# A change to a kernel

A Trainium2 kernel in Tile. Each change is traced through the code before it is run; then its result is given, and at the end why.

## The inputs

The reference program's inputs, by name, type and shape:

~~~text
x: float32 [4, 128, 64, 64]
L0_conv_Wq: float32 [128, 128]
L0_conv_bq: float32 [128]
L0_conv_Wk: float32 [128, 128]
L0_conv_bk: float32 [128]
L0_conv_Wv: float32 [128, 128]
L0_conv_bv: float32 [128]
L1_conv_weightsxx: float32 [64, 64, 5]
L1_conv_weightsidentity: float32 [64, 64, 6]
L1_conv_XhatXhat: float32 [128, 128, 5, 5]
L1_conv_identity: float32 [128, 128, 1, 1]
L1_conv_indsxx: int32 [5, 5]
L1_conv_indsidentity: int32 [5, 5]
L2_conv_Wx: float32 [128, 128]
L2_conv_bx: float32 [128]
L2_conv_Wp: float32 [128, 128]
L2_conv_bp: float32 [128]
L2_conv_f_conv_w: float32 [64, 4]
L2_conv_f_conv_b: float32 [64]
L2_conv_f_Wd: float32 [64, 64]
L2_conv_f_bd: float32 [64]
L2_conv_f_WB: float32 [64, 64]
L2_conv_f_WC: float32 [64, 64]
L2_conv_f_Alog: float32 [64, 64]
L2_conv_f_D: float32 [64]
L2_conv_r_conv_w: float32 [64, 4]
L2_conv_r_conv_b: float32 [64]
L2_conv_r_Wd: float32 [64, 64]
L2_conv_r_bd: float32 [64]
L2_conv_r_WB: float32 [64, 64]
L2_conv_r_WC: float32 [64, 64]
L2_conv_r_Alog: float32 [64, 64]
L2_conv_r_D: float32 [64]
L3_conv_offset_w1: float32 [128, 128, 3, 3]
L3_conv_offset_b1: float32 [128]
L3_conv_offset_w2: float32 [18, 128, 1, 1]
L3_conv_offset_b2: float32 [18]
L3_conv_main_w: float32 [128, 128, 3, 3]
L3_conv_main_b: float32 [128]
~~~

## The kernel

This version passes the check below. Parts that the changes do not touch are left out, as marked.

~~~python
from contextlib import ExitStack
from itertools import chain
import concourse.bass as bass
import concourse.tile as tile
from concourse import mybir
from concourse._compat import with_exitstack
from concourse.masks import make_identity
F32 = mybir.dt.float32
I32 = mybir.dt.int32
AF = mybir.ActivationFunctionType
ALU = mybir.AluOpType
AX = mybir.AxisListType
PSUM = bass.MemoryType.PSUM
DRAM = bass.MemoryType.DRAM
P = 128
GROUPS = 32
GN_EPS = 1e-5
CH = 1024
MM = 512
HALF = P // 2
PAD = 2
Z_LOW, Z_HIGH = 1e-25, 1e25
PRODUCT, HOP, PACE = 0.86, 1.8, 3.4
BQ, BK, BX, BP, CONVB, BD, DSKIP, MAINB, CONVW, ALOG = 0, 1, 2, 3, 4, 5, 6, 7, 8, 12
# ... lines 25 to 41 left out
):
    nc = tc.nc
    B, C, H, W = x.shape
    L = H * W
    NCH = L // CH
    NST = vecs.shape[1] - ALOG
    KC = 4
    SG, NI = 32, P // 32
    NTAP = xhat.shape[1]
    HP, WP = H + 2 * PAD, W + 2 * PAD
    NJT = L // P
    NM = L // MM
    TPM = MM // P
    RPM = MM // W
    scale = float(C) ** -0.5
    xf = x.rearrange("b c h w -> b c (h w)")
    of = out.rearrange("b c h w -> b c (h w)")
    const = ctx.enter_context(tc.tile_pool(name="const", bufs=1))
    small = ctx.enter_context(tc.tile_pool(name="small", bufs=2))
    dram = ctx.enter_context(tc.tile_pool(name="dram", bufs=2, space=DRAM))
    ps = ctx.enter_context(tc.tile_pool(name="ps", bufs=1, space=PSUM))
    pools = {}
    def bank(tag, name):
        return ps.tile([P, MM], F32, tag=tag, name=name)
    vec = const.tile([P, ALOG + NST], F32, name="vec")
    nc.scalar.dma_start(vec, vecs)
    wm = const.tile([P, 5, C], F32, name="wm")
    nc.scalar.dma_start(wm, mats)
    wback = const.tile([P, 2, C], F32, name="wback")
# ... lines 71 to 73 left out
    m3 = const.tile([P, main_w.shape[1], C], F32, name="m3")
    nc.scalar.dma_start(m3, main_w)
    ident = const.tile([P, P], F32, name="ident")
    make_identity(nc, ident)
    ones = const.tile([P, P], F32, name="ones")
    nc.gpsimd.memset(ones, 1.0)
    mhalf = const.tile([P, 1], F32, name="mhalf")
    nc.gpsimd.memset(mhalf, -0.5)
    gsz = C // GROUPS
    gmat = const.tile([P, GROUPS, gsz], F32, name="gmat")
# ... lines 84 to 92 left out
    gflat = gmat.rearrange("p g s -> p (g s)")
    def col(i):
        return vec[:, i : i + 1]
    ssm_sb = const.tile([P, 3, HALF], F32, name="ssm_sb")
    nc.scalar.dma_start(ssm_sb, ssm)
    bdiag = const.tile([P, 3, C], F32, name="bdiag")
# ... lines 99 to 102 left out
    NK, NQ = P // SG, NST // NI
    a_neg = const.tile([P, NK * NQ], F32, name="a_neg")
    with tc.tile_pool(name="rates", bufs=1) as tmp:
        every = tmp.tile([P, NK, NQ, NI], F32, name="every")
# ... lines 107 to 112 left out
        mine = tmp.tile([P, NI], F32, name="mine")
# ... lines 114 to 122 left out
    sel = const.tile([P, SG], F32, name="sel")
    nc.vector.tensor_scalar(sel, gmat[:, :, 0], float(gsz), None, ALU.mult)
    skip = const.tile([P, P], F32, name="skip")
    nc.vector.tensor_scalar(skip, ident, col(DSKIP), None, ALU.mult)
    wqk = const.tile([P, C], F32, name="wqk")
    bqk = const.tile([P, 1], F32, name="bqk")
    bv_c = const.tile([P, 1], F32, name="bv_c")
    nc.scalar.dma_start(bv_c, bv.rearrange("o c -> c o"))
    with tc.tile_pool(name="qk", bufs=1) as tmp:
        wt = tmp.tile([P, 2, C], F32, name="wt")
# ... lines 133 to 142 left out
    zall = const.tile([P, B * NJT], F32, name="zall")
    zsel = const.tile([P, 1], F32, name="zsel")
    nc.vector.tensor_reduce(zsel, ident[:, 0:P:32], AX.X, ALU.add)
    wtap = const.tile([P, KC, C], F32, name="wtap")
    edge = const.tile([P, KC - 1], F32, name="edge")
    cbias = const.tile([P, 1], F32, name="cbias")
# ... lines 149 to 161 left out
    cw = const.tile([P, NTAP, C], F32, name="cw")
    def build_conv_weights(tmp):
        xx_sb = tmp.tile([P, NTAP, C], F32, name="xx_sb")
        nc.sync.dma_start(xx_sb, xhat)
        id_sb = tmp.tile([P, C], F32, name="id_sb")
        nc.sync.dma_start(id_sb, identity)
        picked = tmp.tile([P, 2, NTAP, C // 2], F32, name="picked")
        for n, (which, table, inds) in enumerate((("xx", wxx, indsxx), ("id", wid, indsid))):
            nr, oc = table.shape[1], table.shape[2]
            acc = picked[:, n]
            one = cw.rearrange("p k c -> p (k c)")[:, : NTAP * oc]
            one = one.rearrange("p (k o) -> p k o", o=oc)
            tab = tmp.tile([P, nr, oc], F32, name=f"tab{which}")
            nc.sync.dma_start(tab, table)
            ii = tmp.tile([P, NTAP], I32, name=f"ii{which}")
            nc.sync.dma_start(ii, inds.to_broadcast([P, NTAP]))
            fi = tmp.tile([P, NTAP], F32, name=f"fi{which}")
            nc.vector.tensor_copy(fi, ii)
            ng = tmp.tile([P, NTAP], F32, name=f"ng{which}")
            nc.vector.tensor_scalar(ng, fi, 0.0, float(nr), ALU.is_lt, ALU.mult)
            nc.vector.tensor_tensor(fi, fi, ng, ALU.add)
            nc.vector.tensor_scalar(fi, fi, 0.0, float(nr - 1), ALU.max, ALU.min)
            for r in range(nr):
                hit = tmp.tile([P, NTAP], F32, name=f"hit{which}{r}")
                nc.vector.tensor_scalar(hit, fi, float(r), None, ALU.is_equal)
                hit_b = hit.unsqueeze(2).to_broadcast([P, NTAP, oc])
                tab_b = tab[:, r : r + 1, :].to_broadcast([P, NTAP, oc])
                if r == 0:
                    nc.vector.tensor_tensor(acc, tab_b, hit_b, ALU.mult)
                else:
                    nc.vector.tensor_tensor(one, tab_b, hit_b, ALU.mult)
                    nc.vector.tensor_tensor(acc, acc, one, ALU.add)
                yield HOP
        for t in range(2):
            def every(ap):
                return ap.rearrange("p k (o t) -> p k o t", t=2)[:, :, :, t]
            idb = id_sb.rearrange("p (o t) -> p o t", t=2)[:, :, t].unsqueeze(1)
            idb = idb.to_broadcast([P, NTAP, C // 2])
            nc.vector.tensor_tensor(every(xx_sb), every(xx_sb), picked[:, 0], ALU.mult)
            nc.vector.tensor_tensor(every(cw), picked[:, 1], idb, ALU.mult)
            yield HOP
        nc.vector.tensor_tensor(cw, cw, xx_sb, ALU.add)
    ASIZE, VSIZE = (H + 4) * (W + 4), (H + 2) * (W + 2)
    NRING = 8
    def stats_tile(name):
        return small.tile([P, NM, 6], F32, tag="gn_st", name=f"st_{name}")
    def group_norm(st, name):
        mv = small.tile([P, 2], F32, tag="gn_mv", name=f"mv_{name}")
        nc.vector.bn_aggr(mv, st.rearrange("p a b -> p (a b)"))
        yield HOP
        pm = bank("s", f"pm_{name}")
        nc.tensor.matmul(pm[:, 0:1], gflat, mv[:, 0:1], start=True, stop=True)
        gm = small.tile([P, 1], F32, tag="gn_gm", name=f"gm_{name}")
        nc.vector.tensor_copy(gm, pm[:, 0:1])
        d = small.tile([P, 1], F32, tag="gn_d", name=f"d_{name}")
        nc.vector.tensor_tensor(d, mv[:, 0:1], gm, ALU.subtract)
        v = small.tile([P, 1], F32, tag="gn_v", name=f"v_{name}")
        nc.vector.scalar_tensor_tensor(v, d, d, mv[:, 1:2], ALU.mult, ALU.add)
        yield HOP
        pv = bank("z", f"pv_{name}")
        nc.tensor.matmul(pv[:, 0:1], gflat, v, start=True, stop=True)
        ve = small.tile([P, 1], F32, tag="gn_ve", name=f"ve_{name}")
        nc.vector.tensor_scalar(ve, pv[:, 0:1], GN_EPS, None, ALU.add)
        rs = small.tile([P, 1], F32, tag="gn_rs", name=f"rs_{name}")
        nc.gpsimd.tensor_tensor(rs, ve, mhalf, ALU.pow)
        yield HOP
        return gm, rs
    def attention_start(b, xs, xn):
        st = stats_tile(f"a{b}")
        for i in range(NM):
            nc.vector.bn_stats(st[:, i, :], xs[:, bass.ts(i, MM)])
            yield PRODUCT
        gm, rs = yield from group_norm(st, f"a{b}")
        for i in range(4):
            cut = bass.ts(i, L // 4)
            nc.vector.tensor_scalar(xn[:, cut], xs[:, cut], gm, rs, ALU.subtract, ALU.mult)
            yield 0.3
    def attention(b, xs, xn, st, safe):
        v = pools["big"].tile([P, VSIZE], F32, tag="V", name=f"v_{b}")
# ... lines 241 to 250 left out
        ring = pools["big"].tile([P, NRING, MM], F32, tag="xt", name=f"pt_{b}")
        later = {}
        rq, acc, zp, mb = {}, {}, {}, {}
        N = NM * NJT
        def after(u, n, f, *args):
            later.setdefault(u + n, []).append((f, args))
        def queries(blk):
            pr = bank("s", f"pr_{b}_{blk}")
            nc.tensor.matmul(pr, wqk, xn[:, bass.ts(blk, MM)], start=True, stop=True)
            rq[blk] = pools["bg"].tile([P, MM], F32, tag="r", name=f"r_{b}_{blk}")
            nc.scalar.activation(rq[blk], pr, AF.Identity, bias=bqk)
        def row_max(blk):
            part = small.tile([P, TPM, NM], F32, tag="part", name=f"part_{b}_{blk}")
# ... lines 264 to 271 left out
            m = small.tile([P, TPM], F32, tag="rmax", name=f"rmax_{b}_{blk}")
# ... lines 273 to 275 left out
            mb[blk] = pools["bg"].tile([P, MM], F32, tag="w", bufs=4, name=f"mb_{b}_{blk}")
            nc.scalar.copy(mb[blk], pb)
        def spread(dst, cols):
            for t in range(TPM):
                nc.tensor.matmul(
                    dst[:, bass.ts(t, P)], cols[:, t : t + 1].to_broadcast([P, P]), ident,
                    start=True, stop=True,
                )
        def scores(u):
            blk, j = divmod(u, NJT)
            sc = bank("s", f"sc_{b}_{u}")
            nc.tensor.matmul(sc, xn[:, bass.ts(j, P)], rq[blk], start=True, stop=True)
            pt = ring[:, u % NRING, :]
            if safe:
                nc.vector.tensor_tensor(pt, sc, mb[blk], ALU.subtract)
                nc.scalar.activation(pt, pt, AF.Exp)
            else:
                nc.scalar.activation(pt, sc, AF.Exp)
        def values(u):
            blk, j = divmod(u, NJT)
            if j == 0:
                acc[blk] = bank("a", f"acc_{b}_{blk}")
            nc.tensor.matmul(
                acc[blk], v[:, j, :], ring[:, u % NRING, :], start=j == 0, stop=j == NJT - 1
            )
        def sums(u):
            blk, j = divmod(u, NJT)
            if j == 3:
                zp[blk] = bank("z", f"zp_{b}_{blk}")
            for g in range(4):
                nc.tensor.matmul(
                    zp[blk][g * 32 : (g + 1) * 32, :], ones[:, :32],
                    ring[:, (u - 3 + g) % NRING, :], start=j == 3, stop=j == NJT - 1,
                    tile_position=(0, g * 32), skip_group_check=True,
                )
        state = {}
        def evict(blk):
            raw = pools["bg"].tile([P, MM], F32, tag="raw", bufs=1, name=f"raw_{b}_{blk}")
            nc.scalar.copy(raw, acc.pop(blk))
            zs = pools["bg"].tile([P, MM], F32, tag="zs", bufs=1, name=f"zs_{b}_{blk}")
            nc.scalar.copy(zs, zp.pop(blk))
            state[blk] = raw, zs
        def turn(blk):
            raw, zs = state[blk]
            pz = bank("z", f"pz_{b}_{blk}")
            for t in range(TPM):
                nc.tensor.matmul(
                    pz[:, t : t + 1], zs[:, bass.ts(t, P)], zsel, start=True, stop=True
                )
            z = zall[:, b * NJT + blk * TPM : b * NJT + (blk + 1) * TPM]
            nc.vector.tensor_copy(z, pz[:, :TPM])
            zr = small.tile([P, TPM], F32, tag="zr", name=f"zr_{b}_{blk}")
            nc.vector.reciprocal(zr, z)
            state[blk] = raw, zr
        def settle(blk):
            raw, zr = state.pop(blk)
            pb = bank("z", f"pzb_{b}_{blk}")
            spread(pb, zr)
            cut = bass.ts(blk, MM)
            nc.vector.tensor_tensor(raw, raw, pb, ALU.mult)
            nc.vector.scalar_tensor_tensor(xs[:, cut], raw, bv_c, xs[:, cut], ALU.add, ALU.add)
            nc.vector.bn_stats(st[:, blk, :], xs[:, cut])
        queries(0)
        for u in range(N + 7):
# ... lines 340 to 362 left out
            for f, args in later.pop(u, ()):
                f(*args)
                cost += PRODUCT
            yield cost or HOP
    def conv(b, xs, tag, st, weights, k, finish, name):
        pad = k // 2
        hp, wp = H + 2 * pad, W + 2 * pad
        size = {"A": ASIZE, "V": VSIZE}[tag]
        xp = pools["big"].tile([P, size], F32, tag=tag, name=f"xp{name}_{b}")
        xp = xp[:, : hp * wp].rearrange("p (h w) -> p h w", w=wp)
        nc.gpsimd.memset(xp[:, :pad, :], 0.0)
        nc.gpsimd.memset(xp[:, hp - pad :, :], 0.0)
        nc.gpsimd.memset(xp[:, pad : hp - pad, :pad], 0.0)
        nc.gpsimd.memset(xp[:, pad : hp - pad, wp - pad :], 0.0)
        gm, rs = yield from group_norm(st, f"{name}{b}")
        xh = xs.rearrange("p (h w) -> p h w", w=W)
        for i in range(4):
            h0, h1 = i * H // 4, (i + 1) * H // 4
            nc.vector.tensor_scalar(
                xp[:, pad + h0 : pad + h1, pad : pad + W], xh[:, h0:h1, :], gm, rs,
                ALU.subtract, ALU.mult,
            )
        done = None
        for i in range(NM):
            acc = bank("saz"[i % 3], f"pc{name}_{b}_{i}")
            for t in range(k * k):
                dy, dx = divmod(t, k)
                y = i * RPM + dy
                nc.tensor.matmul(
                    acc.rearrange("p (r w) -> p r w", w=W), weights[:, t, :],
                    xp[:, y : y + RPM, dx : dx + W], start=t == 0, stop=t == k * k - 1,
                )
                if t == 2 and done is not None:
                    finish(*done)
                if t % 3 == 2:
                    yield 3 * PRODUCT
            yield (k * k % 3) * PRODUCT
            done = i, acc
        yield HOP
        finish(*done)
    def scan_prep(b, xs, st, mats4):
        bc, dd, dxd, xcd, xsd = mats4
        pad = KC - 1
        xn = pools["big"].tile([P, VSIZE], F32, tag="V", name=f"xn2_{b}")
        nc.gpsimd.memset(xn[:, :pad], 0.0)
        nc.gpsimd.memset(xn[:, pad + L : 2 * pad + L], 0.0)
        gm, rs = yield from group_norm(st, f"s{b}")
        for i in range(4):
            cut = slice(i * L // 4, (i + 1) * L // 4)
            to = slice(pad + cut.start, pad + cut.stop)
            nc.vector.tensor_scalar(xn[:, to], xs[:, cut], gm, rs, ALU.subtract, ALU.mult)
        nc.sync.dma_start(xsd, xs)
        xc = pools["big"].tile([P, ASIZE], F32, tag="A", name=f"xc_{b}")[:, :L]
        for i in range(NM):
            pt = bank("saz"[i % 3], f"pt_{b}_{i}")
            t = i * MM
            for k in range(KC):
# ... lines 420 to 434 left out
        for c in range(NCH):
            nc.sync.dma_start(xcd[c], xc[:, bass.ts(c, CH)])
        yield HOP
        delta = pools["big"].tile([P, L], F32, tag="xt", name=f"delta_{b}")
        e = pools["big"].tile([P, L], F32, tag="xf", name=f"e_{b}")
        u1 = pools["big"].tile([P, VSIZE], F32, tag="V", name=f"u1_{b}")[:, :L]
        for i in range(NM):
            cut = bass.ts(i, MM)
            pz = bank("saz"[3 * i % 3], f"pz_{b}_{i}")
            nc.tensor.matmul(pz, bdiag[:, 0, :], xc[:, cut], start=True, stop=True)
            nc.vector.tensor_scalar(delta[:, cut], pz, col(BD), 0.0, ALU.add, ALU.max)
            nc.scalar.activation(e[:, cut], pz, AF.Abs, bias=col(BD))
            nc.scalar.activation(e[:, cut], e[:, cut], AF.Exp, scale=-1.0)
            nc.vector.tensor_scalar(u1[:, cut], e[:, cut], 1.0, None, ALU.add)
            nc.vector.scalar_tensor_tensor(
                e[:, cut], u1[:, cut], 1.0, e[:, cut], ALU.subtract, ALU.subtract
            )
            for m in range(2):
                pb = bank("az"[m], f"pbc{m}_{b}_{i}")
                nc.tensor.matmul(pb, bdiag[:, 1 + m, :], xc[:, cut], start=True, stop=True)
                bs = pools["bg"].tile([P, MM], F32, tag="w", bufs=4, name=f"bs{m}_{b}_{i}")
                nc.scalar.copy(bs, pb)
                c, h = divmod(i, CH // MM)
                nc.sync.dma_start(bc[m][c][:, bass.ts(h, MM)], bs)
            yield 4 * PRODUCT
        for i in range(2):
            cut = bass.ts(i, L // 2)
            nc.scalar.activation(u1[:, cut], u1[:, cut], AF.Ln)
        yield HOP
        for c in range(NCH):
            cut = bass.ts(c, CH)
            nc.vector.tensor_tensor(u1[:, cut], u1[:, cut], e[:, cut], ALU.subtract)
            nc.vector.tensor_tensor(delta[:, cut], delta[:, cut], u1[:, cut], ALU.add)
            nc.sync.dma_start(dd[c], delta[:, cut])
            nc.vector.tensor_tensor(e[:, cut], delta[:, cut], xc[:, cut], ALU.mult)
            nc.sync.dma_start(dxd[c], e[:, cut])
            yield HOP
    def scan_core(b, mats4, ynd):
        (bmat, cmat), dd, dxd, xcd, _ = mats4
        KG = NK // 2
        ticks = [
            (c, d, q, g)
            for c in range(NCH) for d in range(2) for q in range(NQ) for g in range(KG)
        ]
        rows, rep, exps, dbs, hcs, hold, yacc, xcs = {}, {}, {}, {}, {}, {}, {}, {}
        last = small.tile([P, NK * NQ], F32, tag="last", name=f"last_{b}")
        def to_pool(i):
            return i % 3 == 2
        def at(i):
            c, d, q, g = ticks[i]
            n = (d * KG + g) * NQ + q
            return slice(n, n + 1)
        def load(i):
            c, d, q, g = ticks[i]
            if q == 0:
                for name, src in (("de", dd), ("dx", dxd)):
                    t = pools["rep"].tile([P, CH], F32, tag=name, name=f"{name}_{b}_{c}_{d}_{g}")
                    k = d * KG + g
                    src = src[c, k * SG : (k + 1) * SG].unsqueeze(1)
                    nc.sync.dma_start(t, src.to_broadcast([SG, NI, CH]))
                    rep[name, c, d, g] = t
            if g == 0:
                for name, src in (("b", bmat), ("c", cmat)):
                    t = pools["rows"].tile([P, CH], F32, tag=name, name=f"{name}r_{b}_{c}_{d}_{q}")
                    n = d * NST + q * NI
                    nc.sync.dma_start(t, src[c, n : n + NI].unsqueeze(0).to_broadcast([SG, NI, CH]))
                    rows[name, c, d, q] = t
            if d == 0 and q == NQ - 2 and g == 0:
                xcs[c] = pools["rows"].tile([P, CH], F32, tag="xc", bufs=1, name=f"xcr_{b}_{c}")
                nc.sync.dma_start(xcs[c], xcd[c])
        def decay(i, h):
            c, d, q, g = ticks[i]
            if h == 0:
                exps[i] = ps.tile([P, CH], F32, tag="da", bufs=2, name=f"da_{b}_{i}")
            cut = bass.ts(h, MM)
            nc.scalar.activation(
                exps[i][:, cut], rep["de", c, d, g][:, cut], AF.Exp, scale=a_neg[:, at(i)]
            )
        def drive(i):
            c, d, q, g = ticks[i]
            dbs[i] = pools["rows"].tile([P, CH], F32, tag="db", name=f"db_{b}_{i}")
            nc.gpsimd.tensor_tensor(dbs[i], rep["dx", c, d, g], rows["b", c, d, q], ALU.mult)
        def recur(i):
            c, d, q, g = ticks[i]
            hc = pools["hc"].tile([P, CH], F32, tag="hc", name=f"hc_{b}_{i}")
            da = exps.pop(i)
            h = hc if to_pool(i) else da
            nc.vector.tensor_tensor_scan(
                h, da, dbs.pop(i), 0.0 if c == 0 else last[:, at(i)], ALU.mult, ALU.add
            )
            if not to_pool(i):
                nc.vector.tensor_tensor(hc, h, rows["c", c, d, q], ALU.mult)
            hcs[i], hold[i] = hc, h
        def keep(i):
            h = hold.pop(i)
            if ticks[i][0] + 1 < NCH:
                nc.scalar.copy(last[:, at(i)], h[:, CH - 1 : CH])
        def weigh(i):
            c, d, q, g = ticks[i]
            if to_pool(i):
                nc.gpsimd.tensor_tensor(hcs[i], hcs[i], rows["c", c, d, q], ALU.mult)
        def collect(i):
            c, d, q, g = ticks[i]
            if g + 1 < KG:
                return
            if q == 0:
                yacc[0] = bank("y", f"y_{b}_{c}_{d}")
            y = yacc[0]
            for h in range(CH // MM):
                for gg in range(KG):
                    r = h * HALF + gg * SG
                    nc.tensor.matmul(
                        y[r : r + SG, :], sel, hcs[i - KG + 1 + gg][:, bass.ts(h, MM)],
                        start=q == 0, stop=False, tile_position=(0, r), skip_group_check=True,
                    )
            for gg in range(KG):
                del hcs[i - KG + 1 + gg]
            if q + 1 < NQ:
                return
            for h in range(CH // MM):
                r = slice(h * HALF, (h + 1) * HALF)
                nc.tensor.matmul(
                    y[r, :], skip[:, d * HALF : (d + 1) * HALF], xcs[c][:, bass.ts(h, MM)],
                    start=False, stop=True, tile_position=(0, h * HALF), skip_group_check=True,
                )
            ys = pools["bg"].tile([P, MM], F32, tag="ys", name=f"ys_{b}_{c}_{d}")
            nc.scalar.copy(ys if d == 0 else ys[:, ::-1], y)
            for h in range(CH // MM):
                r = slice(h * HALF, (h + 1) * HALF)
                m = c * (CH // MM) + h
                nc.sync.dma_start(ynd[m if d == 0 else NM - 1 - m][r, :], ys[r, :])
        n = len(ticks)
        def do(step, i, *args):
            if 0 <= i < n:
                step(i, *args)
        for i in range(-6, n + 4):
            do(load, i + 6)
            do(drive, i + 2)
            do(keep, i - 1)
            do(decay, i + 1, 0)
            do(recur, i)
            do(weigh, i - 1)
            do(collect, i - 3)
            yield
            do(decay, i + 1, 1)
            yield
    def scan_end(b, xs, st, ynd):
        for i in range(NM):
            yt = pools["bg"].tile([P, MM], F32, tag="w", bufs=4, name=f"yt_{b}_{i}")
            nc.sync.dma_start(yt, ynd[i])
            cut = bass.ts(i, MM)
            po = bank("saz"[i % 3], f"po_{b}_{i}")
            nc.tensor.matmul(po, wback[:, i % 2, :], yt, start=True, stop=True)
            nc.vector.scalar_tensor_tensor(
                xs[:, cut], po, col(BP), xs[:, cut], ALU.add, ALU.add
            )
            nc.vector.bn_stats(st[:, i, :], xs[:, cut])
            yield PRODUCT
    def program(safe):
        mats4, ynds = {}, {}
        def front(b):
            xs = pools["big"].tile([P, L], F32, tag="xf", name=f"x_{b}")
            for c in range(NCH):
                nc.sync.dma_start(xs[:, bass.ts(c, CH)], xf[b][:, bass.ts(c, CH)])
            xn = pools["big"].tile([P, ASIZE], F32, tag="A", name=f"xn0_{b}")[:, :L]
            def rest():
                st = stats_tile(f"e{b}")
                yield from attention(b, xs, xn, st, safe)
                st2 = stats_tile(f"s{b}")
                def add(i, acc):
                    cut = bass.ts(i, MM)
                    nc.vector.tensor_tensor(xs[:, cut], acc, xs[:, cut], ALU.add)
                    nc.vector.bn_stats(st2[:, i, :], xs[:, cut])
                yield from conv(b, xs, "A", st, cw, 5, add, "e")
                def mat(name):
                    return dram.tile([NCH, P, CH], F32, tag=name, name=f"{name}_{b}")
                mats4[b] = (
                    [mat("bm"), mat("cm")], mat("dd"), mat("dxd"), mat("xcd"),
                    dram.tile([P, L], F32, tag="xsd", name=f"xsd_{b}"),
                )
                ynds[b] = dram.tile([NM, P, MM], F32, tag="ynd", name=f"ynd_{b}")
                yield from scan_prep(b, xs, st2, mats4[b])
            return attention_start(b, xs, xn), rest()
        def back(b):
            xs = pools["big"].tile([P, L], F32, tag="xt", name=f"xt_{b}")
            nc.sync.dma_start(xs, mats4[b][4])
            st = stats_tile(f"m{b}")
            yield from scan_end(b, xs, st, ynds[b])
            def put(i, acc):
                cut = bass.ts(i, MM)
                nc.vector.scalar_tensor_tensor(
                    xs[:, cut], acc, col(MAINB), xs[:, cut], ALU.add, ALU.add
                )
                nc.sync.dma_start(of[b][:, cut], xs[:, cut])
            yield from conv(b, xs, "V", st, m3, 3, put, "m")
        def both(*gens):
            gens = list(gens)
            while gens:
                for g in list(gens):
                    cost = next(g, None)
                    if cost is None:
                        gens.remove(g)
                    else:
                        yield cost
        def drain(gen):
            for _ in gen:
                pass
        with ExitStack() as es, tc.manual_schedule():
            pools["big"] = es.enter_context(tc.tile_pool(name=f"big{safe}", bufs=1))
            pools["bg"] = es.enter_context(tc.tile_pool(name=f"bg{safe}", bufs=2))
            start, rest = front(0)
            if not safe:
                with tc.tile_pool(name="tables", bufs=1) as tmp:
                    drain(start)
                    for _ in build_conv_weights(tmp):
                        next(rest)
            else:
                drain(start)
            pools["rep"] = es.enter_context(tc.tile_pool(name=f"rep{safe}", bufs=3))
            pools["rows"] = es.enter_context(tc.tile_pool(name=f"rows{safe}", bufs=3))
            pools["hc"] = es.enter_context(tc.tile_pool(name=f"hc{safe}", bufs=6))
            drain(rest)
            for b in range(B):
                work = iter(())
                if b > 0:
                    work = back(b - 1)
                if b + 1 < B:
                    start, rest = front(b + 1)
                    work = chain(both(work, start), rest)
                credit = 0.0
                for _ in scan_core(b, mats4[b], ynds[b]):
                    credit = min(credit + PACE / 2, PACE)
                    while credit > 0:
                        credit -= next(work, PACE)
                drain(work)
            drain(back(B - 1))
    program(False)
    fit = small.tile([P, B * NJT], F32, tag="fit", bufs=1, name="fit")
    nc.vector.tensor_scalar(fit, zall, Z_LOW, None, ALU.is_ge)
    low = small.tile([P, B * NJT], F32, tag="low", bufs=1, name="low")
    nc.vector.tensor_scalar(low, zall, Z_HIGH, None, ALU.is_le)
    nc.vector.tensor_tensor(fit, fit, low, ALU.mult)
    fits = small.tile([P, 1], F32, tag="fits", bufs=1, name="fits")
    nc.vector.tensor_reduce(fits, fit, AX.X, ALU.add)
    out_of_range = small.tile([P, 1], I32, tag="oor", bufs=1, name="out_of_range")
# ... lines 680 to 685 left out
def _arrays(i):
    import numpy as np
    l0, l1, l2, l3 = ("L0_conv_", "L1_conv_", "L2_conv_", "L3_conv_")
    def both(name):
        return np.concatenate([np.asarray(i[f"{l2}f_{name}"]), np.asarray(i[f"{l2}r_{name}"])])
    def c_of(a):
        return np.asarray(a).reshape(P, -1)
# ... lines 693 to 695 left out
    def radial(a):
        return np.repeat(np.asarray(a).transpose(1, 2, 0), 2, axis=0)
    def taps(a):
        a = np.asarray(a)
        return a.transpose(1, 2, 3, 0).reshape(a.shape[1], -1, a.shape[0])
# ... lines 701 to 715 left out
def kernel(**inputs):
# ... lines 717 to 721 left out
    args = [
        nc.dram_tensor(k, v.shape, mybir.dt.from_np(v.dtype), kind="ExternalInput").ap()
# ... lines 724 to 726 left out
    args.append(nc.dram_tensor("out_0_dram", shape, F32, kind="ExternalOutput").ap())
# ... lines 728 to 732 left out
~~~

## The check

Each version is built for the chip and then run in the instruction-level simulator with its race detector on. The run must end, and the outputs must be finite and agree with the reference within bounds. A version can fail by a data race, a semaphore race, a deadlock, NaN or inf, wrong values, a read of memory that it has not written, or a refusal by the build. The simulator fills memory that was never written with NaN and refuses most reads of bytes that still belong to an earlier tile. Tile gives a tile its slot at its first write; tiles of one tag take their slots in the order in which the code first writes them, while other ready work may be reordered; a deadlock over slots is found when the kernel is built.

## Change 1, to the kernel above

~~~diff
--- before.py
+++ after.py
@@ -20,7 +20,7 @@
 HALF = P // 2
 PAD = 2
 Z_LOW, Z_HIGH = 1e-25, 1e25
-PRODUCT, HOP, PACE = 0.86, 1.8, 3.4
+PRODUCT, HOP, ENDPACE, SPARE, AHEAD = 0.86, 1.8, 1.6, 16, 4
 BQ, BK, BX, BP, CONVB, BD, DSKIP, MAINB, CONVW, ALOG = 0, 1, 2, 3, 4, 5, 6, 7, 8, 12
 @with_exitstack
 def conv_preact_kernel(
@@ -204,12 +204,12 @@
     ASIZE, VSIZE = (H + 4) * (W + 4), (H + 2) * (W + 2)
     NRING = 8
     def stats_tile(name):
-        return small.tile([P, NM, 6], F32, tag="gn_st", name=f"st_{name}")
-    def group_norm(st, name):
+        return small.tile([P, NM, 6], F32, tag=f"gn_st{name[0]}", name=f"st_{name}")
+    def group_norm(st, name, banks="sz"):
         mv = small.tile([P, 2], F32, tag="gn_mv", name=f"mv_{name}")
         nc.vector.bn_aggr(mv, st.rearrange("p a b -> p (a b)"))
-        yield HOP
-        pm = bank("s", f"pm_{name}")
+        yield PRODUCT
+        pm = bank(banks[0], f"pm_{name}")
         nc.tensor.matmul(pm[:, 0:1], gflat, mv[:, 0:1], start=True, stop=True)
         gm = small.tile([P, 1], F32, tag="gn_gm", name=f"gm_{name}")
         nc.vector.tensor_copy(gm, pm[:, 0:1])
@@ -217,26 +217,29 @@
         nc.vector.tensor_tensor(d, mv[:, 0:1], gm, ALU.subtract)
         v = small.tile([P, 1], F32, tag="gn_v", name=f"v_{name}")
         nc.vector.scalar_tensor_tensor(v, d, d, mv[:, 1:2], ALU.mult, ALU.add)
-        yield HOP
-        pv = bank("z", f"pv_{name}")
+        pv = bank(banks[1], f"pv_{name}")
         nc.tensor.matmul(pv[:, 0:1], gflat, v, start=True, stop=True)
         ve = small.tile([P, 1], F32, tag="gn_ve", name=f"ve_{name}")
         nc.vector.tensor_scalar(ve, pv[:, 0:1], GN_EPS, None, ALU.add)
         rs = small.tile([P, 1], F32, tag="gn_rs", name=f"rs_{name}")
         nc.gpsimd.tensor_tensor(rs, ve, mhalf, ALU.pow)
+        nb = small.tile([P, 1], F32, tag="gn_nb", name=f"nb_{name}")
+        nc.vector.scalar_tensor_tensor(nb, gm, -1.0, rs, ALU.mult, ALU.mult)
         yield HOP
-        return gm, rs
-    def attention_start(b, xs, xn):
+        return rs, nb
+    def normalise(dst, src, gn):
+        nc.scalar.activation(dst, src, AF.Identity, scale=gn[0], bias=gn[1])
+    def attention_start(b, xs):
         st = stats_tile(f"a{b}")
         for i in range(NM):
             nc.vector.bn_stats(st[:, i, :], xs[:, bass.ts(i, MM)])
             yield PRODUCT
-        gm, rs = yield from group_norm(st, f"a{b}")
+        return (yield from group_norm(st, f"a{b}", "aa"))
+    def attention(b, xs, gn, st, safe):
+        xn = pools["big"].tile([P, ASIZE], F32, tag="A", name=f"xn0_{b}")[:, :L]
         for i in range(4):
             cut = bass.ts(i, L // 4)
-            nc.vector.tensor_scalar(xn[:, cut], xs[:, cut], gm, rs, ALU.subtract, ALU.mult)
-            yield 0.3
-    def attention(b, xs, xn, st, safe):
+            normalise(xn[:, cut], xs[:, cut], gn)
         v = pools["big"].tile([P, VSIZE], F32, tag="V", name=f"v_{b}")
         v = v[:, : NJT * C].rearrange("p (j c) -> p j c", c=C)
         for i in range(NM):
@@ -332,8 +335,8 @@
             pb = bank("z", f"pzb_{b}_{blk}")
             spread(pb, zr)
             cut = bass.ts(blk, MM)
-            nc.vector.tensor_tensor(raw, raw, pb, ALU.mult)
-            nc.vector.scalar_tensor_tensor(xs[:, cut], raw, bv_c, xs[:, cut], ALU.add, ALU.add)
+            nc.vector.tensor_tensor(pb, raw, pb, ALU.mult)
+            nc.vector.scalar_tensor_tensor(xs[:, cut], pb, bv_c, xs[:, cut], ALU.add, ALU.add)
             nc.vector.bn_stats(st[:, blk, :], xs[:, cut])
         queries(0)
         for u in range(N + 7):
@@ -364,7 +367,7 @@
                 f(*args)
                 cost += PRODUCT
             yield cost or HOP
-    def conv(b, xs, tag, st, weights, k, finish, name):
+    def conv(b, xs, tag, st, weights, k, finish, name, residual=False):
         pad = k // 2
         hp, wp = H + 2 * pad, W + 2 * pad
         size = {"A": ASIZE, "V": VSIZE}[tag]
@@ -374,14 +377,11 @@
         nc.gpsimd.memset(xp[:, hp - pad :, :], 0.0)
         nc.gpsimd.memset(xp[:, pad : hp - pad, :pad], 0.0)
         nc.gpsimd.memset(xp[:, pad : hp - pad, wp - pad :], 0.0)
-        gm, rs = yield from group_norm(st, f"{name}{b}")
+        gn = yield from group_norm(st, f"{name}{b}")
         xh = xs.rearrange("p (h w) -> p h w", w=W)
         for i in range(4):
             h0, h1 = i * H // 4, (i + 1) * H // 4
-            nc.vector.tensor_scalar(
-                xp[:, pad + h0 : pad + h1, pad : pad + W], xh[:, h0:h1, :], gm, rs,
-                ALU.subtract, ALU.mult,
-            )
+            normalise(xp[:, pad + h0 : pad + h1, pad : pad + W], xh[:, h0:h1, :], gn)
         done = None
         for i in range(NM):
             acc = bank("saz"[i % 3], f"pc{name}_{b}_{i}")
@@ -390,13 +390,16 @@
                 y = i * RPM + dy
                 nc.tensor.matmul(
                     acc.rearrange("p (r w) -> p r w", w=W), weights[:, t, :],
-                    xp[:, y : y + RPM, dx : dx + W], start=t == 0, stop=t == k * k - 1,
+                    xp[:, y : y + RPM, dx : dx + W],
+                    start=t == 0, stop=t == k * k - 1 and not residual,
                 )
                 if t == 2 and done is not None:
                     finish(*done)
                 if t % 3 == 2:
                     yield 3 * PRODUCT
-            yield (k * k % 3) * PRODUCT
+            if residual:
+                nc.tensor.matmul(acc, ident, xs[:, bass.ts(i, MM)], start=False, stop=True)
+            yield PRODUCT
             done = i, acc
         yield HOP
         finish(*done)
@@ -406,12 +409,15 @@
         xn = pools["big"].tile([P, VSIZE], F32, tag="V", name=f"xn2_{b}")
         nc.gpsimd.memset(xn[:, :pad], 0.0)
         nc.gpsimd.memset(xn[:, pad + L : 2 * pad + L], 0.0)
-        gm, rs = yield from group_norm(st, f"s{b}")
-        for i in range(4):
+        gn = yield from group_norm(st, f"s{b}")
+        for i in (0, 3, 1, 2):
             cut = slice(i * L // 4, (i + 1) * L // 4)
-            to = slice(pad + cut.start, pad + cut.stop)
-            nc.vector.tensor_scalar(xn[:, to], xs[:, cut], gm, rs, ALU.subtract, ALU.mult)
+            normalise(xn[:, pad + cut.start : pad + cut.stop], xs[:, cut], gn)
         nc.sync.dma_start(xsd, xs)
+        return scan_operands(b, xn, mats4)
+    def scan_operands(b, xn, mats4):
+        bc, dd, dxd, xcd, xsd = mats4
+        pad = KC - 1
         xc = pools["big"].tile([P, ASIZE], F32, tag="A", name=f"xc_{b}")[:, :L]
         for i in range(NM):
             pt = bank("saz"[i % 3], f"pt_{b}_{i}")
@@ -436,105 +442,117 @@
             nc.sync.dma_start(xcd[c], xc[:, bass.ts(c, CH)])
         yield HOP
         delta = pools["big"].tile([P, L], F32, tag="xt", name=f"delta_{b}")
-        e = pools["big"].tile([P, L], F32, tag="xf", name=f"e_{b}")
         u1 = pools["big"].tile([P, VSIZE], F32, tag="V", name=f"u1_{b}")[:, :L]
+        pzs = {}
+        def digits(i):
+            cut = bass.ts(i, MM)
+            pz = pzs.pop(i)
+            nc.vector.tensor_scalar(u1[:, cut], pz, 1.0, None, ALU.add)
+            nc.vector.scalar_tensor_tensor(
+                pz, u1[:, cut], 1.0, pz, ALU.subtract, ALU.subtract
+            )
+            nc.vector.tensor_tensor(delta[:, cut], delta[:, cut], pz, ALU.subtract)
         for i in range(NM):
             cut = bass.ts(i, MM)
-            pz = bank("saz"[3 * i % 3], f"pz_{b}_{i}")
+            pz = bank("sz"[i % 2], f"pz_{b}_{i}")
             nc.tensor.matmul(pz, bdiag[:, 0, :], xc[:, cut], start=True, stop=True)
-            nc.vector.tensor_scalar(delta[:, cut], pz, col(BD), 0.0, ALU.add, ALU.max)
-            nc.scalar.activation(e[:, cut], pz, AF.Abs, bias=col(BD))
-            nc.scalar.activation(e[:, cut], e[:, cut], AF.Exp, scale=-1.0)
-            nc.vector.tensor_scalar(u1[:, cut], e[:, cut], 1.0, None, ALU.add)
-            nc.vector.scalar_tensor_tensor(
-                e[:, cut], u1[:, cut], 1.0, e[:, cut], ALU.subtract, ALU.subtract
-            )
+            nc.scalar.activation(delta[:, cut], pz, AF.Relu, bias=col(BD))
+            nc.scalar.activation(pz, pz, AF.Abs, bias=col(BD))
+            nc.scalar.activation(pz, pz, AF.Exp, scale=-1.0)
+            pzs[i] = pz
+            yield PRODUCT
+            if i > 0:
+                digits(i - 1)
             for m in range(2):
-                pb = bank("az"[m], f"pbc{m}_{b}_{i}")
+                pb = bank("a", f"pbc{m}_{b}_{i}")
                 nc.tensor.matmul(pb, bdiag[:, 1 + m, :], xc[:, cut], start=True, stop=True)
                 bs = pools["bg"].tile([P, MM], F32, tag="w", bufs=4, name=f"bs{m}_{b}_{i}")
                 nc.scalar.copy(bs, pb)
                 c, h = divmod(i, CH // MM)
                 nc.sync.dma_start(bc[m][c][:, bass.ts(h, MM)], bs)
-            yield 4 * PRODUCT
+                yield PRODUCT
+        digits(NM - 1)
+        yield HOP
         for i in range(2):
             cut = bass.ts(i, L // 2)
             nc.scalar.activation(u1[:, cut], u1[:, cut], AF.Ln)
         yield HOP
         for c in range(NCH):
             cut = bass.ts(c, CH)
-            nc.vector.tensor_tensor(u1[:, cut], u1[:, cut], e[:, cut], ALU.subtract)
             nc.vector.tensor_tensor(delta[:, cut], delta[:, cut], u1[:, cut], ALU.add)
             nc.sync.dma_start(dd[c], delta[:, cut])
-            nc.vector.tensor_tensor(e[:, cut], delta[:, cut], xc[:, cut], ALU.mult)
-            nc.sync.dma_start(dxd[c], e[:, cut])
+            nc.gpsimd.tensor_tensor(u1[:, cut], delta[:, cut], xc[:, cut], ALU.mult)
+            nc.sync.dma_start(dxd[c], u1[:, cut])
             yield HOP
-    def scan_core(b, mats4, ynd):
-        (bmat, cmat), dd, dxd, xcd, _ = mats4
-        KG = NK // 2
+    KG = NK // 2
+    TICKS = NCH * 2 * NQ * KG
+    def scan_core(mats4, ynds, before):
         ticks = [
-            (c, d, q, g)
+            (b, c, d, q, g) for b in range(B)
             for c in range(NCH) for d in range(2) for q in range(NQ) for g in range(KG)
         ]
-        rows, rep, exps, dbs, hcs, hold, yacc, xcs = {}, {}, {}, {}, {}, {}, {}, {}
-        last = small.tile([P, NK * NQ], F32, tag="last", name=f"last_{b}")
+        rows, rep, exps, dbs, hcs, hold, yacc, xcs, last = {}, {}, {}, {}, {}, {}, {}, {}, {}
         def to_pool(i):
-            return i % 3 == 2
+            return i % 5 in (1, 3) if ticks[i][0] + 1 < B else i % 3 == 2
         def at(i):
-            c, d, q, g = ticks[i]
+            b, c, d, q, g = ticks[i]
             n = (d * KG + g) * NQ + q
             return slice(n, n + 1)
         def load(i):
-            c, d, q, g = ticks[i]
+            b, c, d, q, g = ticks[i]
+            (bmat, cmat), dd, dxd, xcd, _ = mats4[b]
             if q == 0:
                 for name, src in (("de", dd), ("dx", dxd)):
                     t = pools["rep"].tile([P, CH], F32, tag=name, name=f"{name}_{b}_{c}_{d}_{g}")
                     k = d * KG + g
                     src = src[c, k * SG : (k + 1) * SG].unsqueeze(1)
                     nc.sync.dma_start(t, src.to_broadcast([SG, NI, CH]))
-                    rep[name, c, d, g] = t
+                    rep[name, b, c, d, g] = t
             if g == 0:
                 for name, src in (("b", bmat), ("c", cmat)):
                     t = pools["rows"].tile([P, CH], F32, tag=name, name=f"{name}r_{b}_{c}_{d}_{q}")
                     n = d * NST + q * NI
                     nc.sync.dma_start(t, src[c, n : n + NI].unsqueeze(0).to_broadcast([SG, NI, CH]))
-                    rows[name, c, d, q] = t
+                    rows[name, b, c, d, q] = t
             if d == 0 and q == NQ - 2 and g == 0:
-                xcs[c] = pools["rows"].tile([P, CH], F32, tag="xc", bufs=1, name=f"xcr_{b}_{c}")
-                nc.sync.dma_start(xcs[c], xcd[c])
+                xcs[b, c] = pools["rows"].tile([P, CH], F32, tag="xc", bufs=1, name=f"xcr_{b}_{c}")
+                nc.sync.dma_start(xcs[b, c], xcd[c])
         def decay(i, h):
-            c, d, q, g = ticks[i]
+            b, c, d, q, g = ticks[i]
             if h == 0:
-                exps[i] = ps.tile([P, CH], F32, tag="da", bufs=2, name=f"da_{b}_{i}")
+                exps[i] = ps.tile([P, CH], F32, tag="da", bufs=2, name=f"da_{i}")
             cut = bass.ts(h, MM)
             nc.scalar.activation(
-                exps[i][:, cut], rep["de", c, d, g][:, cut], AF.Exp, scale=a_neg[:, at(i)]
+                exps[i][:, cut], rep["de", b, c, d, g][:, cut], AF.Exp, scale=a_neg[:, at(i)]
             )
         def drive(i):
-            c, d, q, g = ticks[i]
-            dbs[i] = pools["rows"].tile([P, CH], F32, tag="db", name=f"db_{b}_{i}")
-            nc.gpsimd.tensor_tensor(dbs[i], rep["dx", c, d, g], rows["b", c, d, q], ALU.mult)
+            b, c, d, q, g = ticks[i]
+            dbs[i] = pools["rows"].tile([P, CH], F32, tag="db", name=f"db_{i}")
+            nc.gpsimd.tensor_tensor(dbs[i], rep["dx", b, c, d, g], rows["b", b, c, d, q], ALU.mult)
         def recur(i):
-            c, d, q, g = ticks[i]
-            hc = pools["hc"].tile([P, CH], F32, tag="hc", name=f"hc_{b}_{i}")
+            b, c, d, q, g = ticks[i]
+            hc = pools["hc"].tile([P, CH], F32, tag="hc", name=f"hc_{i}")
             da = exps.pop(i)
             h = hc if to_pool(i) else da
             nc.vector.tensor_tensor_scan(
-                h, da, dbs.pop(i), 0.0 if c == 0 else last[:, at(i)], ALU.mult, ALU.add
+                h, da, dbs.pop(i), 0.0 if c == 0 else last[b][:, at(i)], ALU.mult, ALU.add
             )
             if not to_pool(i):
-                nc.vector.tensor_tensor(hc, h, rows["c", c, d, q], ALU.mult)
+                nc.vector.tensor_tensor(hc, h, rows["c", b, c, d, q], ALU.mult)
             hcs[i], hold[i] = hc, h
         def keep(i):
+            b, c, d, q, g = ticks[i]
             h = hold.pop(i)
-            if ticks[i][0] + 1 < NCH:
-                nc.scalar.copy(last[:, at(i)], h[:, CH - 1 : CH])
+            if b not in last:
+                last[b] = small.tile([P, NK * NQ], F32, tag="last", name=f"last_{b}")
+            if c + 1 < NCH:
+                nc.scalar.copy(last[b][:, at(i)], h[:, CH - 1 : CH])
         def weigh(i):
-            c, d, q, g = ticks[i]
+            b, c, d, q, g = ticks[i]
             if to_pool(i):
-                nc.gpsimd.tensor_tensor(hcs[i], hcs[i], rows["c", c, d, q], ALU.mult)
+                nc.gpsimd.tensor_tensor(hcs[i], hcs[i], rows["c", b, c, d, q], ALU.mult)
         def collect(i):
-            c, d, q, g = ticks[i]
+            b, c, d, q, g = ticks[i]
             if g + 1 < KG:
                 return
             if q == 0:
@@ -554,7 +572,7 @@
             for h in range(CH // MM):
                 r = slice(h * HALF, (h + 1) * HALF)
                 nc.tensor.matmul(
-                    y[r, :], skip[:, d * HALF : (d + 1) * HALF], xcs[c][:, bass.ts(h, MM)],
+                    y[r, :], skip[:, d * HALF : (d + 1) * HALF], xcs[b, c][:, bass.ts(h, MM)],
                     start=False, stop=True, tile_position=(0, h * HALF), skip_group_check=True,
                 )
             ys = pools["bg"].tile([P, MM], F32, tag="ys", name=f"ys_{b}_{c}_{d}")
@@ -562,71 +580,81 @@
             for h in range(CH // MM):
                 r = slice(h * HALF, (h + 1) * HALF)
                 m = c * (CH // MM) + h
-                nc.sync.dma_start(ynd[m if d == 0 else NM - 1 - m][r, :], ys[r, :])
+                nc.sync.dma_start(ynds[b][m if d == 0 else NM - 1 - m][r, :], ys[r, :])
         n = len(ticks)
         def do(step, i, *args):
             if 0 <= i < n:
                 step(i, *args)
-        for i in range(-6, n + 4):
-            do(load, i + 6)
+        for i in range(-AHEAD, n + 4):
+            if (i + AHEAD) % TICKS == 0 and i + AHEAD < n:
+                before((i + AHEAD) // TICKS)
             do(drive, i + 2)
             do(keep, i - 1)
             do(decay, i + 1, 0)
             do(recur, i)
             do(weigh, i - 1)
             do(collect, i - 3)
-            yield
+            yield i
             do(decay, i + 1, 1)
-            yield
-    def scan_end(b, xs, st, ynd):
-        for i in range(NM):
+            do(load, i + AHEAD)
+            yield i
+    def scan_end(b, xs, st, ynd, xsd, pieces):
+        for i in pieces:
+            cut = bass.ts(i, MM)
             yt = pools["bg"].tile([P, MM], F32, tag="w", bufs=4, name=f"yt_{b}_{i}")
             nc.sync.dma_start(yt, ynd[i])
-            cut = bass.ts(i, MM)
+            xr = pools["bg"].tile([P, MM], F32, tag="r", name=f"xr_{b}_{i}")
+            nc.sync.dma_start(xr, xsd[:, cut])
+            yield HOP
             po = bank("saz"[i % 3], f"po_{b}_{i}")
-            nc.tensor.matmul(po, wback[:, i % 2, :], yt, start=True, stop=True)
-            nc.vector.scalar_tensor_tensor(
-                xs[:, cut], po, col(BP), xs[:, cut], ALU.add, ALU.add
+            nc.tensor.matmul(po, wback[:, i % 2, :], yt, start=True, stop=False)
+            nc.tensor.matmul(po, ident, xr, start=False, stop=True)
+            nc.scalar.activation(xs[:, cut], po, AF.Identity, bias=col(BP))
+            nc.vector.bn_stats(st[:, i, :], xs[:, cut])
+            yield 2 * PRODUCT
+    def program(safe):
+        mats4, ynds, xss, gns, ends = {}, {}, {}, {}, {}
+        def start(b):
+            xss[b] = pools["big"].tile([P, L], F32, tag="xf", name=f"x_{b}")
+            for c in range(NCH):
+                nc.sync.dma_start(xss[b][:, bass.ts(c, CH)], xf[b][:, bass.ts(c, CH)])
+            gns[b] = yield from attention_start(b, xss[b])
+        def front(b):
+            xs = xss[b]
+            st = stats_tile(f"e{b}")
+            yield from attention(b, xs, gns[b], st, safe)
+            st2 = stats_tile(f"s{b}")
+            def add(i, acc):
+                cut = bass.ts(i, MM)
+                nc.vector.tensor_tensor(xs[:, cut], acc, xs[:, cut], ALU.add)
+                nc.vector.bn_stats(st2[:, i, :], xs[:, cut])
+            yield from conv(b, xs, "A", st, cw, 5, add, "e")
+            def mat(name):
+                return dram.tile([NCH, P, CH], F32, tag=name, name=f"{name}_{b}")
+            mats4[b] = (
+                [mat("bm"), mat("cm")], mat("dd"), mat("dxd"), mat("xcd"),
+                dram.tile([P, L], F32, tag="xsd", bufs=B, name=f"xsd_{b}"),
             )
-            nc.vector.bn_stats(st[:, i, :], xs[:, cut])
-            yield PRODUCT
-    def program(safe):
-        mats4, ynds = {}, {}
-        def front(b):
-            xs = pools["big"].tile([P, L], F32, tag="xf", name=f"x_{b}")
-            for c in range(NCH):
-                nc.sync.dma_start(xs[:, bass.ts(c, CH)], xf[b][:, bass.ts(c, CH)])
-            xn = pools["big"].tile([P, ASIZE], F32, tag="A", name=f"xn0_{b}")[:, :L]
-            def rest():
-                st = stats_tile(f"e{b}")
-                yield from attention(b, xs, xn, st, safe)
-                st2 = stats_tile(f"s{b}")
-                def add(i, acc):
-                    cut = bass.ts(i, MM)
-                    nc.vector.tensor_tensor(xs[:, cut], acc, xs[:, cut], ALU.add)
-                    nc.vector.bn_stats(st2[:, i, :], xs[:, cut])
-                yield from conv(b, xs, "A", st, cw, 5, add, "e")
-                def mat(name):
-                    return dram.tile([NCH, P, CH], F32, tag=name, name=f"{name}_{b}")
-                mats4[b] = (
-                    [mat("bm"), mat("cm")], mat("dd"), mat("dxd"), mat("xcd"),
-                    dram.tile([P, L], F32, tag="xsd", name=f"xsd_{b}"),
-                )
-                ynds[b] = dram.tile([NM, P, MM], F32, tag="ynd", name=f"ynd_{b}")
-                yield from scan_prep(b, xs, st2, mats4[b])
-            return attention_start(b, xs, xn), rest()
+            ynds[b] = dram.tile([NM, P, MM], F32, tag="ynd", bufs=B, name=f"ynd_{b}")
+            operands = yield from scan_prep(b, xs, st2, mats4[b])
+            yield from both(operands, start(b + 1) if b + 1 < B else iter(()))
+        def end(b, pieces):
+            if b not in ends:
+                xs = pools["big"].tile([P, L], F32, tag="xt", name=f"xt_{b}")
+                ends[b] = xs, stats_tile(f"m{b}")
+            yield from scan_end(b, *ends[b], ynds[b], mats4[b][4], pieces)
         def back(b):
-            xs = pools["big"].tile([P, L], F32, tag="xt", name=f"xt_{b}")
-            nc.sync.dma_start(xs, mats4[b][4])
-            st = stats_tile(f"m{b}")
-            yield from scan_end(b, xs, st, ynds[b])
+            xs, st = ends[b]
             def put(i, acc):
                 cut = bass.ts(i, MM)
-                nc.vector.scalar_tensor_tensor(
-                    xs[:, cut], acc, col(MAINB), xs[:, cut], ALU.add, ALU.add
-                )
-                nc.sync.dma_start(of[b][:, cut], xs[:, cut])
-            yield from conv(b, xs, "V", st, m3, 3, put, "m")
+                if b + 1 < B:
+                    to = pools["bg"].tile([P, MM], F32, tag="w", bufs=4, name=f"o_{b}_{i}")
+                    nc.scalar.activation(to, acc, AF.Identity, bias=col(MAINB))
+                else:
+                    to = xs[:, cut]
+                    nc.vector.scalar_tensor_tensor(to, acc, col(MAINB), to, ALU.add, ALU.add)
+                nc.sync.dma_start(of[b][:, cut], to)
+            yield from conv(b, xs, "V", st, m3, 3, put, "m", residual=b + 1 < B)
         def both(*gens):
             gens = list(gens)
             while gens:
@@ -636,37 +664,49 @@
                         gens.remove(g)
                     else:
                         yield cost
+        def idle(ticks):
+            for _ in range(ticks):
+                yield pace
         def drain(gen):
-            for _ in gen:
-                pass
+            return sum(gen)
         with ExitStack() as es, tc.manual_schedule():
             pools["big"] = es.enter_context(tc.tile_pool(name=f"big{safe}", bufs=1))
             pools["bg"] = es.enter_context(tc.tile_pool(name=f"bg{safe}", bufs=2))
-            start, rest = front(0)
+            drain(start(0))
+            first, cost = front(0), 0.0
             if not safe:
                 with tc.tile_pool(name="tables", bufs=1) as tmp:
-                    drain(start)
                     for _ in build_conv_weights(tmp):
-                        next(rest)
-            else:
-                drain(start)
+                        cost += next(first)
             pools["rep"] = es.enter_context(tc.tile_pool(name=f"rep{safe}", bufs=3))
             pools["rows"] = es.enter_context(tc.tile_pool(name=f"rows{safe}", bufs=3))
             pools["hc"] = es.enter_context(tc.tile_pool(name=f"hc{safe}", bufs=6))
-            drain(rest)
-            for b in range(B):
-                work = iter(())
-                if b > 0:
-                    work = back(b - 1)
+            cost += drain(first)
+            work = iter(())
+            pace = cost / (TICKS - SPARE)
+            def before(b):
+                nonlocal work, pace
+                drain(work)
                 if b + 1 < B:
-                    start, rest = front(b + 1)
-                    work = chain(both(work, start), rest)
-                credit = 0.0
-                for _ in scan_core(b, mats4[b], ynds[b]):
-                    credit = min(credit + PACE / 2, PACE)
-                    while credit > 0:
-                        credit -= next(work, PACE)
-                drain(work)
+                    work = front(b + 1)
+                else:
+                    pace = ENDPACE
+                    work = chain(
+                        idle(2 * AHEAD),
+                        *(chain(end(a, range(NM)), back(a)) for a in range(B - 1)),
+                    )
+            inner = range(NM // 4, NM - NM // 4)
+            outer = [i for i in range(NM) if i not in inner]
+            credit = 0.0
+            for i in scan_core(mats4, ynds, before):
+                if i == B * TICKS - TICKS // NCH + 6 and inner:
+                    work = chain(work, end(B - 1, inner))
+                    inner = None
+                credit = min(credit + pace / 2, pace)
+                while credit > 0:
+                    credit -= next(work, pace)
+            drain(work)
+            drain(end(B - 1, outer))
             drain(back(B - 1))
     program(False)
     fit = small.tile([P, B * NJT], F32, tag="fit", bufs=1, name="fit")
~~~

### Trace

1. Hunks in order.
 - Constants: PACE goes; ENDPACE, SPARE, AHEAD arrive.
 - `stats_tile`: one tag per first letter.
 - `group_norm`: bank choice, new `gn_nb`, returns `rs, nb`. `normalise`: on ScalarE.
 - `attention_start` uses banks "aa"; `attention` allocates `xn0` (A).
 - `settle`: product kept in `pb` (z).
 - `conv`: optional identity matmul.
 - `scan_prep` split; `scan_operands` drops `e` (xf), works in `pz` (s/z), `pb` in a.
 - `scan_core`: all batches in one run, loads 4 ahead, new keys.
 - `scan_end`: reads `xsd` pieces into tag "r".
 - `program`: `start`, `front`, `end`, `back`, `before`; xsd and ynd get bufs=B.

2. Normalisation algebra. `scalar_tensor_tensor(nb, gm, -1.0, rs, mult, mult)` gives -gm*rs. ScalarE then forms rs*x - gm*rs, equal to (x-gm)*rs. The Trainium skill on ScalarE permits [P,1] pointers for scale and bias. All callers (`attention`, `conv`, `scan_prep`) take the pair as `gn`.

3. Lifetime of `gns[b+1]`: made at the end of `front(b)`, read at the start of `front(b+1)`. Tags gn_rs and gn_nb have two slots. Does another group_norm fall between? `back` runs only once the last front is drained, by `before(B-1)`. None falls between.

4. Softplus. `delta = Relu(pz+BD)`, then pz becomes exp(-|pz+BD|). `digits`: u1 = 1+e; pz = (u1-1)-e; delta -= pz; later delta += ln(u1). The old code gave delta + ln(u1) - err, the same sum. Each VectorE instruction has one PSUM input, and 4-byte writes into PSUM are legal by the PSUM page. GpSimd receives only delta, xc and u1, all SBUF.

5. Banks in `scan_operands`. i=0: pz in s. i=1: pz in z, then `digits(0)` frees s. i=2: s is taken after that. i=7: z, with `digits(7)` after the loop. `start(b+1)` interleaves through `both`, but its pm and pv use bank a, each written and read between two yields; pbc in a likewise. No tile is held across a yield there.

6. Big slots. The last read of x_b in xf is `dma_start(xsd, xs)`, emitted in `scan_prep` before `start(b+1)` begins. V: xn2 is read by the pt loop, then u1 takes it. xt: ring, then delta, then xt_b only after the last front. Writes of each new tile come after the old tile's last reader in the text.

7. Residual matmuls. `stop=... and not residual`, then `matmul(acc, ident, xs..., start=False, stop=True)`: acc has its bits set by t=0, so the add holds. In `back` with b+1<B the result goes to a separate tile `to`, so xs stays intact. `scan_end`: wback with start=True, then ident with xr. Values agree with the old adds.

8. Scan loads. NK=4, KG=2; with L=4096 (ring of 8*512 shares delta's tag), NCH=4 and NM=8. NQ=4 is assumed from 16 states, so TICKS=64. First trip: i=-4 calls before(0), then load(0). Drive(0) is at i=-2, decay(0) at i=-1. Middle: at i even, load(i+4) takes the rows slot of ticks i-2 and i-1; weigh(i-1) stands earlier in that iteration. rep, 3 slots: load(8k+9) at i=8k+5 replaces a tile whose last reader is decay(8k+6, 1), emitted one line earlier. Last trip: loads stop at n-1.

9. xc has one slot. Its load for tick 16c+20 is emitted at i=16c+16, but the skip matmul of tick 15 in chunk c runs at i=16c+18. The sync queue therefore blocks for about two ticks. Can a PE instruction inside this window need a later sync DMA? Across batches the window is relative i=0 to 2; `idle(2 * AHEAD)` uses 8 ticks from i=-4, so `end` starts at i=4 or later. That window closes.

10. The window at relative i=16 to 18 in the last batch stays. `end` spends 1.8 then 1.72 per piece, with 0.8 credit per yield. A cycle needs the yt DMA at the second yield of i=16 and its po matmul by the second yield of i=17. With D the debt carried from the earlier pace, this needs D+3.52j in [20.0, 20.6): roughly one phase in six. `yield HOP` between DMA and matmul usually carries the matmul past the collect. D depends on costs in left-out lines of attention and scan_prep, so it cannot be formed here.

11. The front's own sync work: the bs DMAs share 4 "w" slots, and a blocked sync queue could stop ScalarE. `pace = cost / (TICKS - SPARE)` ends a front near relative i=44. The operands take only the last few ticks, between the xc windows 32-34 and 48-50. This suspicion closes.

12. DRAM pieces. `end(B-1, inner)` starts at relative i=54. inner is 2..5, whose halves come from c=1,2 in both directions; the last is collected at i=50. outer runs after the scan. `end(0)` starts at i=4 or later and `end(B-2)` after it, so after collect of its last tick at i=2. xsd and ynd are made anew for each batch, so no earlier batch is overwritten. The mats of batch b+1 are written only after before(b), after every load of b-1.

13. `last[b]` is created in keep and first read at c=1, 16 ticks on. keep(i-1) stands before weigh(i-1), and before decay(i+1, 0) which takes the da slot again. Pool choice by `i % 5 in (1, 3)` is the same in recur and weigh.

14. Python: `drain` sums numbers only; `nonlocal work, pace` binds program's names, and `idle` reads pace when it runs. SBUF growth is about 1 KiB of statistics.

15. Weighing. No certain fault was found. The remaining risk is the slot cycle of step 10, possible only at an unlucky phase. The riskiest new access is `end`'s DMA-fed matmul beside the single xc slot, which `yield HOP` and `idle(2 * AHEAD)` mostly keep apart. The forecast is a pass, with deadlock as the runner-up.

Verdict before the run: it passes the check (chance of passing: 73 in 100).

### Result

The version passed the check. It also gave the right result on a Trainium2 chip.

## Why change 1 passed

A near version deadlocked:

~~~text
DeadlockException: Deadlock detected!
Tile db_474_12670 (needed by I-12671, InstTensorTensor from kernel.py::531) is waiting for a slot of tag 'db' of pool 'rowsFalse' (bufs=3); all of that tag's slots are held by db_471_12597, db_472_12629, db_473_12658.
Tile da_473_12672 (needed by I-12673, InstActivation from kernel.py::525) is waiting for a slot of tag 'da' of pool 'ps' (bufs=2); all of that tag's slots are held by da_471_12631, da_472_12660.
Tile cr_1_3_0_14_12625 (needed by I-12626, InstDMACopy from kernel.py::515) is waiting for a slot of tag 'c' of pool 'rowsFalse' (bufs=3); all of that tag's slots are held by cr_1_3_0_11_12492, cr_1_3_0_12_12523, cr_1_3_0_13_12554.
[cut]
~~~

From that version to this one:

~~~diff
--- before.py
+++ after.py
@@ -21,5 +21,5 @@
 PAD = 2
 Z_LOW, Z_HIGH = 1e-25, 1e25
-PRODUCT, HOP, ENDPACE, SPARE, AHEAD = 0.86, 1.8, 1.6, 16, 6
+PRODUCT, HOP, ENDPACE, SPARE, AHEAD = 0.86, 1.8, 1.6, 16, 4
 BQ, BK, BX, BP, CONVB, BD, DSKIP, MAINB, CONVW, ALOG = 0, 1, 2, 3, 4, 5, 6, 7, 8, 12
 @with_exitstack
@@ -589,5 +589,4 @@
             if (i + AHEAD) % TICKS == 0 and i + AHEAD < n:
                 before((i + AHEAD) // TICKS)
-            do(load, i + AHEAD)
             do(drive, i + 2)
             do(keep, i - 1)
@@ -598,4 +597,5 @@
             yield i
             do(decay, i + 1, 1)
+            do(load, i + AHEAD)
             yield i
     def scan_end(b, xs, st, ynd, xsd, pieces):
@@ -665,4 +665,7 @@
                     else:
                         yield cost
+        def idle(ticks):
+            for _ in range(ticks):
+                yield pace
         def drain(gen):
             return sum(gen)
@@ -690,5 +693,6 @@
                     pace = ENDPACE
                     work = chain(
-                        *(chain(end(a, range(NM)), back(a)) for a in range(B - 1))
+                        idle(2 * AHEAD),
+                        *(chain(end(a, range(NM)), back(a)) for a in range(B - 1)),
                     )
             inner = range(NM // 4, NM - NM // 4)
~~~

The fragile place is the in-order sync queue feeding three `rows` slots. The load for even tick i+4 reuses the slot of ticks i-2 and i-1. With `AHEAD` at 4 and `do(load, i + AHEAD)` after the second decay, `weigh(i-1)` and both decays already stand earlier. The third-slot `rep` reload likewise follows its last decay by one line.

The near version put `do(load, i + AHEAD)` first with `AHEAD` at 6. The message fixes the counts: `cr_1_3_0_14` is tick 476 when NQ is 16, so it was issued at i=470. It waits for `cr_1_3_0_11`, used by ticks 470 and 471, whose readers come later, up to `weigh(471)` at i=472 (`471 % 5` is 1, so tick 471 goes to Pool). Every later sync DMA queues behind it. Slots `da_471` and `db_471` are still held, so `recur(471)` had not released them.

The link closing the circle is cut from the message. It is likely a `bn_stats` of `start(3)` waiting for its x load behind that load.

The original kernel also loaded six ahead, first in the iteration. It had no `end(B - 1, inner)` inside the scan. At its `PACE` the `scan_end` pieces of `back(b - 1)` ran in the first iterations, before i=0, where a rows load first waits on a reader issued later. Its `front(b + 1)` also issued the x loads before the scan's own loads; likely that protected it; not run apart. The rule comes from code and message: a load must not wait on a reader issued later while that reader, or work ahead of it, needs a DMA queued behind the load.

The trace in hindsight. The forecast was right. Step 8's rows and rep order decided it.
Step 8, "TICKS=64": the near message implies NQ=16 and 256 ticks; its NQ was a guess. Its rep indices are wrong with it: the load of tick 32k+33 at i=32k+29 follows `decay(32k+30, 1)`, still by one line.
Step 9, "blocks for about two ticks": never. The xc load is at i=64c+24; the previous chunk's skip matmul came at 64c+2. Its cross-batch window at relative i=0 to 2 does not exist either.
Step 10, "The window at relative i=16 to 18": no such window.
Step 11, "near relative i=44": about 236; its xc windows do not exist.
Step 12, "relative i=54" and "i=50": 198 and 194.
Step 13, "16 ticks on": 64.
Step 15, "the remaining risk is the slot cycle of step 10": that cycle cannot form. The pass leaves no slot deadlock open.

To carry over. When a prefetch distance or the place of a load in a software pipeline changes, check for each rotating tag that the last reader of the slot being reused is issued before the load, since other DMA-fed work shares that queue. Keep an unprinted loop size symbolic instead of guessing it.
